# A change to a kernel

A Trainium2 kernel in raw Bass. Each change is traced through the code before it is run; then its result is given, and at the end why.

## The inputs

From the reference program:

~~~python
kernel_name = 'mk_gnn_ffn_d1_gnn_r8_c888c3'
~~~

The reference program's inputs, by name, type and shape:

~~~text
x: float32 [6250, 256]
src: int32 [100000]
dst: int32 [100000]
L0_gnn_W_dis: float32 [16, 256]
L0_ffn_Wr: float32 [256, 8]
L0_ffn_br: float32 [8]
L0_ffn_W1: float32 [8, 256, 256]
L0_ffn_b1: float32 [8, 256]
L0_ffn_g1: float32 [8, 256]
L0_ffn_be1: float32 [8, 256]
L0_ffn_m1: float32 [8, 256]
L0_ffn_v1: float32 [8, 256]
L0_ffn_W2: float32 [8, 256, 256]
L0_ffn_b2: float32 [8, 256]
L0_ffn_g2: float32 [8, 256]
L0_ffn_be2: float32 [8, 256]
L0_ffn_m2: float32 [8, 256]
L0_ffn_v2: float32 [8, 256]
L0_ffn_Wo: float32 [8, 256, 256]
L0_ffn_bo: float32 [8, 256]
~~~

## The kernel

This version passes the check below. Parts that the changes do not touch are left out, as marked.

~~~python
from contextlib import ExitStack
import concourse.bass as bass
from concourse import mybir
from concourse.alu_op_type import AluOpType as ALU
ACT = mybir.ActivationFunctionType
AX = mybir.AxisListType
F32 = mybir.dt.float32
F32R = mybir.dt.float32r
BF16 = mybir.dt.bfloat16
I32 = mybir.dt.int32
DVE_ENGINE = mybir.EngineType.DVE
PE_ENGINE = mybir.EngineType.PE
P = 128
def graph_mixture(nc, x, src, dst, w_dis, wr, br, bn1, bn2, w1, w2, wo, bo, out):
    N, D = x.shape
    E = src.shape[0]
    Q = w_dis.shape[0]
    NE = wr.shape[1]
    KC = D // P
    NB = -(-N // P)
    TAIL = N - (NB - 1) * P
    ROW = D + Q
    MW = D + 2
    MID = (NB // 2) * P
    LN_EPS, BN_EPS, DEN_EPS = 1e-5, 1e-3, 0.01
    PAD = float(1 << 20)
    H = 2
    TE = H * P
    NT = -(-E // TE)
    TC = -(-NT // P)
    FULL = (TC - 1) * P
    LAST = NT - 1 - FULL
    ETAIL = E - (NT - 1) * TE
    SB = 4
    SUB = SB * H
    STEPS = -(-(NT + NB - 1) // SB) * SB
    NBATCH = STEPS // SB
    RING = 4
    SW = 2 * SUB
    GB = 3
    NG = (NB - 4) // GB + 2
    SIZE = [2] + [GB] * (NG - 2) + [2]
# ... lines 43 to 51 stand in the diff
        return NB - 2 - GB * g if g < NG - 1 else 0
    def due(g):
        return LEAD if g == 0 else LEAD + NE * (g - 1) + 4
    xn_table = nc.dram_tensor("xn_table", [NB * P, ROW], F32)
    dst_rows = nc.dram_tensor("dst_rows", [NBATCH, SUB * P], BF16)
    step_rows = nc.dram_tensor("step_rows", [P, NBATCH * SW], I32)
    wl_rows = nc.dram_tensor("wl_rows", [3 * NE, P, KC * D], F32)
    table_ap, rows_ap, step_ap, wl_ap = xn_table.ap(), dst_rows.ap(), step_rows.ap(), wl_rows.ap()
    top = ExitStack()
    with top:
        def sem(name):
            return top.enter_context(nc.semaphore(name))
        def sb(ctx, name, shape, dt):
            return ctx.enter_context(nc.sbuf_tensor(name, shape, dt))
# ... lines 66 to 68 left out
        bank = [top.enter_context(nc.psum_tensor(f"bank{i}", [P, 512], F32)) for i in range(8)]
# ... lines 70 to 77 left out
        q_parts = sb(top, "q_parts", [P, NB * 3 * Q], BF16)
# ... lines 79 to 83 left out
        step = sb(top, "step", [P, RING, SW], I32)
        hot_t = sb(top, "hot_t", [P, 2, SUB * P], BF16)
        rows = sb(top, "rows", [P, RING, SUB, ROW], F32)
        assert (RING, SUB) == (XB, LC)
        step_dst = step[:].bitcast(F32)
        step_in, bc_in = [sem(f"step_in{r}") for r in range(RING)], [sem(f"bc_in{u}") for u in range(2)]
# ... lines 90 to 96 stand in the diff
        with ExitStack() as pa:
            iota_s = sb(pa, "iota_s", [P, STEPS], F32)
            limit = sb(pa, "limit", [P, STEPS], F32)
            over = sb(pa, "over", [P, STEPS], F32)
            ones = sb(pa, "ones", [P, P], F32)
            tri = sb(pa, "tri", [P, P], F32)
            dst_i = sb(pa, "dst_i", [P, TC, TE], I32)
            src_i = sb(pa, "src_i", [P, TC, TE], I32)
            dst_f = sb(pa, "dst_f", [P, TC, TE], F32)
            dst_r = sb(pa, "dst_r", [P, TC, TE], F32R)
            src_r = sb(pa, "src_r", [P, TC, TE], F32R)
            blk_i = sb(pa, "blk_i", [P, 2, TC], I32)
# ... lines 109 to 112 left out
            scan = sb(pa, "scan", [P, TC], F32)
            zero = sb(pa, "zero", [P, TC], F32)
            t_st = sb(pa, "t_st", [P, TC], F32)
            t_en = sb(pa, "t_en", [P, TC], F32)
            t_fs = sb(pa, "t_fs", [P, TC], F32R)
            flag = sb(pa, "flag", [P, 2], F32)
# ... lines 119 to 125 stand in the diff
            wd_in = sb(pa, "wd_in", [Q, D], F32)
            wd_t = sb(pa, "wd_t", [P, KC, Q], F32)
            par_in = sb(pa, "par_in", [2 * NE, 10, P], F32)
            par = sb(pa, "par", [P, 10, 2 * NE], F32)
            xt = sb(pa, "xt", [P, 2, 2 * KC * P], F32)
            stats = sb(pa, "stats", [P, LC, 6], F32)
# ... lines 132 to 136 left out
            bn_v = sb(pa, "bn_v", [P, 2, 2 * NE], F32)
# ... lines 138 to 145 left out
            rows_s, rows_d, msg_g = below[:, 0:ROW], over[:, 0:ROW], limit[:, 0:MW]
            prod_g = sb(pa, "prod_g", [P, Q], F32)
            e_g = sb(pa, "e_g", [P, 1], F32)
            hot_g = src_i[:].bitcast(F32).rearrange("p c e -> p (c e)")[:, 0:BG * P].rearrange("p (j e) -> p j e", e=P)
            g_idx, g_rows, g_used = sem("g_idx"), sem("g_rows"), sem("g_used")
            g_turn, g_dve, g_hot, g_mm = sem("g_turn"), sem("g_dve"), sem("g_hot"), sem("g_mm")
            NGB = NB // BG
            LG = 3 + 2 * NGB
            edges_in, small_in, x_in = sem("edges_in"), sem("small_in"), [sem(f"x_in{c}") for c in range(CH)]
            wd_here, par_here, wd_turned, wd_ready = sem("wd_here"), sem("par_here"), sem("wd_turned"), sem("wd_ready")
            cleared, consts, plain, zeroed = sem("cleared"), sem("consts"), sem("plain"), sem("zeroed")
            edges_f, dve_a = sem("edges_f"), sem("dve_a")
            n_ready, pref_done = sem("n_ready"), sem("pref_done")
            dprime, sel_ready, sel_used = sem("dprime"), sem("sel_ready"), sem("sel_used")
            evac, rowt_done, rowt_copied = sem("evac"), sem("rowt_done"), sem("rowt_copied")
            step_out, rows_out = sem("step_out"), sem("rows_out")
            part_done, bn_var, bn_sd = sem("part_done"), sem("bn_var"), sem("bn_sd")
            var_ready, sd_ready, rs_ready, xn_ready = sem("var_ready"), sem("sd_ready"), sem("rs_ready"), sem("xn_ready")
            xt_done, xt_copied, q_done, q_copied, q_split = sem("xt_done"), sem("xt_copied"), sem("q_done"), sem("q_copied"), sem("q_split")
            table_out = [sem(f"table_out{c}") for c in range(CH)]
            HW = 15
            raw_in_a = [sem(f"raw_in_a{n}") for n in range(HW)]
# ... lines 168 to 174 stand in the diff
            assert Q_AT <= NB * MW
# ... lines 176 to 182 stand in the diff
            LIMITS = len(edges_of_limits())
            def tiles(eng, body):
                value = eng.value_load(many[0:1, 0:1], min_val=0, max_val=1)
                with eng.If(value > 0):
# ... lines 187 to 191 left out
            def _(sp):
                def load_x(c):
                    if CHUNK[c] == 1:
                        sp.wait_ge(cleared, 3)
                        sp.dma_start(chunk_of(c)[0:TAIL, 0, 0:D], x[(NB - 1) * P:N, :]).then_inc(x_in[c], 16)
                    else:
                        sp.dma_start(chunk_of(c)[:, :, 0:D],
                                     x[FIRST[c] * P:(FIRST[c] + CHUNK[c]) * P, :].rearrange("(b p) d -> p b d", p=P)).then_inc(x_in[c], 16)
                def store_low(first, last):
# ... lines 201 to 221 stand in the diff
                store_low(0, HW)
# ... lines 223 to 230 stand in the diff
                sp.dma_start(flat[0:whole * P, :].rearrange("(c p) e -> p c e", p=P), rows_sb[:, 0:whole, :]).then_inc(rows_out, 16)
                sp.dma_start(flat[whole * P:STEPS, :], rows_sb[0:STEPS - whole * P, whole, :]).then_inc(rows_out, 16)
                sp.wait_ge(rows_out, 32)
                for k in range(2):
                    sp.dma_start(hot_t[:, k % 2, :], rows_ap[k, :].partition_broadcast(P)).then_inc(bc_in[k % 2], 16)
            @block.gpsimd
            def _(pool):
                nc.gpsimd.memset(dst_i[:, TC - 1, :], -int(PAD)).then_inc(cleared, 1)
                nc.gpsimd.memset(src_i[:, TC - 1, :], 0).then_inc(cleared, 1)
                nc.gpsimd.memset(ones[:], 1.0).then_inc(plain, 1)
                nc.gpsimd.memset(zero[:], 0.0).then_inc(plain, 1)
                nc.gpsimd.memset(chunk_of(CH - 1), 0.0).then_inc(cleared, 1)
# ... lines 243 to 247 left out
                nc.gpsimd.iota(iota_s[:], pattern=[[-1, STEPS]], base=STEPS - 1, channel_multiplier=0,
                               allow_small_or_imprecise_dtypes=True).then_inc(consts, 1)
                nc.gpsimd.iota(iota[:], pattern=[[1, P]], base=0, channel_multiplier=0,
                               allow_small_or_imprecise_dtypes=True).then_inc(consts, 1)
                nc.gpsimd.iota(lane[:], pattern=[[0, 1]], base=0, channel_multiplier=1,
                               allow_small_or_imprecise_dtypes=True).then_inc(consts, 1)
                for g, first, last in edges_of_limits():
                    top_block = NB - 1 if g == 0 else first_block(g - 1) - 1
                    nc.gpsimd.memset(limit[:, first:last], float(top_block - MID // P)).then_inc(consts, 1)
                pool.wait_ge(edges_in, 96)
                nc.gpsimd.tensor_scalar(src_r[:], src_i[:], -float(MID), None, ALU.add).then_inc(edges_f, 1)
                nc.gpsimd.tensor_scalar(dst_r[:], dst_i[:], -float(MID), None, ALU.add).then_inc(edges_f, 1)
                for u in range(HW):
                    w = wh[:, u % 3 * NE + u // 3, :]
                    pool.wait_ge(raw_in_a[u], 16)
                    nc.gpsimd.tensor_copy(w, raw_a[u]).then_inc(high_a, 1)
                    pool.wait_ge(high_a, u + 1)
# ... lines 265 to 270 stand in the diff
                    pool.sem_inc(g_turn, 1)
                    for a, c in ((src, src_c), (dst, dst_c)):
                        pool.dma_start(c[0:ne, :], a[bass.ds(t * P, ne)].rearrange("(p e) -> p e", e=1)).then_inc(g_idx, 16)
                    pool.wait_ge(g_idx, 32 * t + 32)
                    pool.sem_inc(g_turn, 1)
                    for c, rows_ in ((src_c, rows_s), (dst_c, rows_d)):
# ... lines 277 to 284 stand in the diff
                def deviations(c):
                    act.wait_ge(var_ready, c + 1)
                    A(sd[:, c, 0:CHUNK[c]], var[:, c, 0:CHUNK[c]], ACT.Sqrt).then_inc(sd_ready, 1)
                def turned(u):
                    c, i, n = PAIRS[u]
                    act.wait_ge(xt_done, u + 1)
                    after(act, q_done, u - 1)
                    nc.scalar.copy(xt[:, u % 2, 0:n * KC * P], bank[5 + u % 2][:, 0:n * KC * P]).then_inc(xt_copied, 1)
                def scores(c):
                    nb = CHUNK[c]
                    act.wait_ge(q_done, last_pair[c] + 1)
                    q = bank[7][:, 0:nb * Q].rearrange("p (b q) -> p b q", q=Q)
                    nc.scalar.mul(chunk_of(c)[:, 0:nb, D:ROW], q, 0.25).then_inc(q_copied, 1)
                def store_table(c):
# ... lines 299 to 304 stand in the diff
                    if i == 0:
                        act.wait_ge(rs_ready, c + 1)
# ... lines 307 to 317 stand in the diff
                        store_table(scored)
                        scored = None
                    if i == 2 and c >= 1:
                        scores(c - 1)
# ... lines 322 to 324 left out
                scores(CH - 2)
                turned(len(PAIRS) - 1)
                store_table(CH - 2)
                scores(CH - 1)
                store_table(CH - 1)
                act.wait_ge(low_out_a, 16 * HW)
# ... lines 331 to 345 stand in the diff
                        mm = nc.tensor.transpose(bank[1][:, n * 2 * NE:(n + 1) * 2 * NE], par_in[:, n, :], ident[0:2 * NE, 0:2 * NE])
                    mm.then_inc(part_done, 1)
                def prefixes():
                    pe.wait_ge(n_ready, 1)
                    nc.tensor.matmul(bank[2][:, 0:TC], tri[:], npair[:], start=True, stop=True)
                    nc.tensor.matmul(bank[2][:, TC:2 * TC], ones[:], npair[:], start=True, stop=True).then_inc(pref_done, 1)
# ... lines 352 to 357 left out
                def rows_turned():
                    pe.wait_ge(evac, 1)
                    for c in range(TC):
                        for h in range(H):
                            mm = nc.tensor.transpose(bank[c // 2][:, (c % 2 * H + h) * P:(c % 2 * H + h + 1) * P],
                                                     dclamp[:, h, c * P:(c + 1) * P], ident[:])
# ... lines 364 to 372 stand in the diff
                            mm = nc.tensor.transpose(bank[5 + u % 2][:, (j * KC + k) * P:(j * KC + k + 1) * P],
                                                     chunk_of(c)[:, i + j, k * P:(k + 1) * P], ident[:])
                    mm.then_inc(xt_done, 1)
                def score(u):
                    c, i, n = PAIRS[u]
# ... lines 378 to 382 left out
                    for j in range(n):
                        for k in range(KC):
                            mm = nc.tensor.matmul(bank[7][:, (i + j) * Q:(i + j + 1) * Q],
                                                  xt[:, u % 2, (j * KC + k) * P:(j * KC + k + 1) * P], wd_t[:, k, :],
                                                  start=(k == 0), stop=(k == KC - 1))
                    mm.then_inc(q_done, 1)
                for u in range(len(PAIRS) + 1):
                    if u < len(PAIRS):
# ... lines 391 to 400 stand in the diff
                        pe.wait_ge(dprime, 1)
                    if SEL <= u < SEL + TC:
                        selection(u - SEL)
                rows_turned()
# ... lines 405 to 412 left out
            def _(dve):
                done = [0]
                def link(ins):
                    done[0] += 1
                    ins.then_inc(dve_a, 1)
                    dve.wait_ge(dve_a, done[0])
                V = nc.vector
                def statistics(c):
                    nb = CHUNK[c]
                    dve.wait_ge(x_in[c], 16)
                    for j in range(nb):
                        last = V.bn_stats(stats[:, j, :], chunk_of(c)[:, j, 0:D])
                    link(last)
                    V.memset(dst_l[:], 0.0)
                    for j in range(nb):
                        last = V.bn_aggr(mv[:, c, j, :], stats[:, j, :])
                    link(last)
                    V.tensor_scalar(var[:, c, 0:nb], mv[:, c, 0:nb, 1], LN_EPS, None, ALU.add).then_inc(var_ready, 1)
                def inverse(c):
                    nb = CHUNK[c]
                    dve.wait_ge(sd_ready, c + 1)
                    link(V.reciprocal(rstd[:, c, 0:nb], sd[:, c, 0:nb]))
                    V.scalar_tensor_tensor(out=shift[:, c, 0:nb], in0=mv[:, c, 0:nb, 0], scalar=-1.0, in1=rstd[:, c, 0:nb],
                                           op0=ALU.mult, op1=ALU.mult).then_inc(rs_ready, 1)
                statistics(0)
                inverse(0)
                dve.wait_ge(wd_turned, 1)
# ... lines 440 to 462 stand in the diff
                link(V.tensor_tensor_scan(scan[:], pref[:, 1, :], zero[:], 0.0, ALU.add, ALU.add))
                link(V.tensor_scalar(flag[:, 0:1], scan[:, TC - 1:TC], float(STEPS), None, ALU.is_gt))
                link(V.tensor_tensor(scan[:], scan[:], pref[:, 1, :], ALU.subtract))
                link(V.tensor_tensor(t_st[:], scan[:], pref[:, 0, :], ALU.add))
# ... lines 467 to 490 stand in the diff
                    V.scalar_tensor_tensor(out=dclamp[:, h, 0:STEPS], in0=below[:], scalar=-float(P), in1=bank[2 + h][:, 0:STEPS],
                                           op0=ALU.mult, op1=ALU.add)
                link(V.memset(dclamp[:, :, STEPS:], -1.0))
                link(V.tensor_scalar(below[:], below[:], -float(MID // P), float(NB - 1 - MID // P), ALU.max, ALU.min))
                link(V.tensor_tensor(over[:], below[:], limit[:], ALU.subtract))
                link(V.tensor_tensor(below[:], below[:], limit[:], ALU.min))
                V.tensor_scalar(at[0:1].rearrange("p k s -> p (k s)"), below[0:1, :], float(MID // P), float(MW), ALU.add, ALU.mult)
                V.tensor_scalar(at[32:33].rearrange("p k s -> p (k s)"), below[32:33, :], float(MID // P), float(3 * Q), ALU.add, ALU.mult)
                link(V.tensor_reduce(flag[:, 1:2], over[:], AX.X, ALU.max))
                link(V.scalar_tensor_tensor(out=flag[:, 0:1], in0=flag[:, 1:2], scalar=0.5, in1=flag[:, 0:1], op0=ALU.is_gt, op1=ALU.max))
                V.tensor_copy(many[:], flag[:, 0:1])
# ... lines 502 to 522 stand in the diff
                V.tensor_copy(bo_s[32:32 + NE], bo_s[0:NE].bitcast(F32))
                V.tensor_tensor(bo_s[64:64 + NE], bo_sb[:], bo_s[0:NE].bitcast(F32), ALU.subtract)
                dve.wait_ge(bn_sd, 1)
                link(V.reciprocal(bn_v[:], bn_d[:]))
                link(V.tensor_tensor(bn_s[:], pv[:, :, 1, :], bn_v[:], ALU.mult))
                link(V.tensor_tensor(bn_c[:], pv[:, :, 0, :], pv[:, :, 3, :], ALU.subtract))
                link(V.tensor_tensor(bn_c[:], bn_c[:], bn_s[:], ALU.mult))
                V.tensor_tensor(bn_c[:], bn_c[:], pv[:, :, 2, :], ALU.add)
                for c in range(0, TC, 2):
                    dve.wait_ge(rowt_done, c + 2)
                    V.tensor_copy(rows_sb[:, c:c + 2, :], bank[c // 2][:].rearrange("p (c e) -> p c e", e=TE)).then_inc(rowt_copied, 1)
                dve.wait_ge(q_copied, CH)
# ... lines 535 to 541 stand in the diff
                dve.sem_inc(g_used, 1)
                def body(t, ne):
                    n = [0]
                    def link(ins):
                        n[0] += 1
                        ins.then_inc(g_dve, 1)
                        dve.wait_ge(g_dve, t * LG + n[0])
# ... lines 549 to 555 left out
                    for c in range(NGB):
                        for j in range(BG):
                            last = V.tensor_scalar(hot_g[0:ne, j, :], iota[0:ne, :], float(j * P), dst_l[0:ne, :], ALU.add, ALU.is_equal)
                        last.then_inc(g_hot, 1)
# ... lines 560 to 562 left out
                        for j in range(BG):
                            a = acc[:, (c * BG + j) * MW:(c * BG + j + 1) * MW]
                            last = V.tensor_tensor(a, a, bank[j][:, 0:MW], ALU.add)
# ... lines 566 to 569 left out
        with ExitStack() as pc:
# ... lines 571 to 602 left out
            hot_t_ready, qd_done, weights_ready = sem("hot_t_ready"), sem("qd_done"), sem("weights_ready")
            hot_ready, msg_ready, product, added = sem("hot_ready"), sem("msg_ready"), sem("product"), sem("added")
            raw_in, wl_out, high_w, low_w = [sem(f"raw_in{n}") for n in range(RV)], [sem(f"wl_out{n}") for n in range(RW)], sem("high_w"), sem("low_w")
            wl_in = [[sem(f"wl_in{n}{u}") for u in range(2)] for n in range(3)]
            tail_zero = sem("tail_zero")
            c_in, c_var, c_sd, c_xhat, c_xt, c_xtf = (sem(n) for n in ("c_in", "c_var", "c_sd", "c_xhat", "c_xt", "c_xtf"))
            c_split, c_lg, c_sub, c_exp, c_gate = (sem(n) for n in ("c_split", "c_lg", "c_sub", "c_exp", "c_gate"))
            c_gt, c_gtf, c_gs, c_bo, c_boa = (sem(n) for n in ("c_gt", "c_gtf", "c_gs", "c_bo", "c_boa"))
            mm_1, mm_2, mm_3 = sem("mm_1"), sem("mm_2"), sem("mm_3")
            relu_1, relu_2, hi_1, hi_2 = sem("relu_1"), sem("relu_2"), sem("hi_1"), sem("hi_2")
            split_1, split_2 = sem("split_1"), sem("split_2")
            gated, c_out, dve_c = sem("gated"), sem("c_out"), sem("dve_c")
# ... lines 615 to 630 left out
            def _(sp):
                def load_step(k):
                    if k >= NBATCH:
                        return
                    if k >= RING:
                        sp.wait_ge(weights_ready, k - RING + 1)
                        sp.wait_ge(hot_ready, (k - RING + 1) * SB)
                    sp.dma_start(step[:, k % RING, :], step_ap[:, k * SW:(k + 1) * SW]).then_inc(step_in[k % RING], 16)
# ... lines 639 to 649 left out
                def load_x(g):
                    nb, rows_g = SIZE[g], group_rows(g)
                    if g == 0:
                        sp.wait_ge(tail_zero, 1)
                    else:
                        sp.wait_ge(c_xt, 2 * g)
                        sp.wait_ge(c_lg, g)
                        sp.wait_ge(c_split, g)
                    sp.dma_start(xng[:, 0:nb, :], table_ap[rows_g, 0:D].rearrange("(b p) d -> p b d", p=P)).then_inc(c_in, 16)
                    if g == 0:
                        sp.dma_start(xg[:, 0, :], x[(NB - 2) * P:(NB - 1) * P, :]).then_inc(c_in, 16)
                        sp.dma_start(xg[0:TAIL, 1, :], x[(NB - 1) * P:N, :]).then_inc(c_in, 16)
                    else:
                        sp.dma_start(xg[:, 0:nb, :], x[rows_g, :].rearrange("(b p) d -> p b d", p=P)).then_inc(c_in, 16)
                def store(g):
                    sp.wait_ge(gated, NE * (g + 1))
                    if g == 0:
                        sp.dma_start(out[(NB - 2) * P:(NB - 1) * P, :], accv[:, NB - 2, 0:D]).then_inc(c_out, 16)
                        sp.dma_start(out[(NB - 1) * P:N, :], accv[0:TAIL, NB - 1, 0:D]).then_inc(c_out, 16)
# ... lines 669 to 671 left out
                def load_raw(v):
                    u, k = divmod(v, KC)
                    if u >= NW:
                        return
                    after(sp, low_w, v - RV + 1)
                    layer, expert = name(u)
                    sp.dma_start(raw[v % RV], (w1, w2, wo)[layer][expert][k * P:(k + 1) * P, :]).then_inc(raw_in[v % RV], 16)
# ... lines 679 to 711 left out
            def _(pool):
# ... lines 713 to 717 left out
            def _(pe):
                M = nc.tensor.matmul
                def q_of_destinations(k):
# ... lines 721 to 724 left out
                    _, block_at = nc.values_load_multi_w_load_instructions(
# ... lines 726 to 731 left out
                def messages(k, s):
# ... lines 733 to 735 left out
                    pe.wait_ge(msg_ready, (n + 1) * H)
# ... lines 737 to 861 left out
            def _(act):
                A = nc.scalar.activation
                def message(k, s):
# ... lines 865 to 869 left out
                    A(rows[:, r, s, 0:D], rows[:, r, s, 0:D], ACT.Copy, scale=rows[:, r, s, D:D + 1]).then_inc(msg_ready, 1)
# ... lines 871 to 879 left out
                def relu(layer, g, e, m, mm, done):
# ... lines 881 to 883 left out
                    A(h_f[:, m, 0:T], zed[m][:, 0:T], ACT.Relu, bias=bn_c[:, layer, 2 * e + m:2 * e + m + 1],
                      scale=bn_s[:, layer, 2 * e + m:2 * e + m + 1]).then_inc(done, 1)
# ... lines 886 to 960 left out
            def _(dve):
                V = nc.vector
                links = [0]
                def link(ins):
                    links[0] += 1
                    ins.then_inc(dve_c, 1)
                    dve.wait_ge(dve_c, links[0])
# ... lines 968 to 972 left out
                def weights(k):
# ... lines 974 to 977 left out
                    dve.wait_ge(gathered[r], 16 * SUB * (k // RING + 1))
# ... lines 979 to 983 left out
                    V.tensor_scalar(rows[:, r, :, D + 1], e_sc[:], -1.0, 0.0, ALU.mult, ALU.max).then_inc(weights_ready, 1)
# ... lines 985 to 991 left out
                def places(k):
                    _, block_at = nc.values_load_multi_w_load_instructions(
# ... lines 994 to 996 left out
                def add(k, s, block_at):
# ... lines 998 to 1001 left out
                    V.tensor_tensor(a, a, prod[s % 2][:, 0:MW], ALU.add).then_inc(added, 1)
                def residual(g, stage):
# ... lines 1004 to 1006 left out
                    if stage == 0:
                        dve.wait_ge(added, due(g) * SB if due(g) < NBATCH else STEPS)
# ... lines 1009 to 1011 left out
                    if stage == 1:
                        dve.wait_ge(c_in, 32 * g + 48)
                        for j in range(nb):
                            last = V.scalar_tensor_tensor(out=a[j], in0=a[j], scalar=accv[:, b + j, D:D + 1], in1=xg[:, j, :], op0=ALU.mult, op1=ALU.add)
                        link(last)
                    if stage == 2:
                        for j in range(nb):
                            last = V.scalar_tensor_tensor(out=a[j], in0=xng[:, j, :], scalar=accv[:, b + j, D + 1:D + 2], in1=a[j], op0=ALU.mult, op1=ALU.add)
                        link(last)
                        V.memset(var3[:, 0:1], 0.0)
                    if stage == 3:
                        for j in range(nb):
                            last = V.bn_stats(st3[:, j, :], a[j])
                        link(last)
                        V.memset(var3[:, 0:1], 0.0)
                        for j in range(nb):
                            last = V.bn_aggr(mv3[:, j, :], st3[:, j, :])
                        link(last)
                        V.tensor_scalar(var3[:, 0:nb], mv3[:, 0:nb, 1], LN_EPS, None, ALU.add).then_inc(c_var, 1)
                def norm(g):
# ... lines 1032 to 1034 left out
                    for j in range(nb):
                        last = V.tensor_scalar(xg[:, j, :], accv[:, b + j, 0:D], mv3[:, j, 0:1], rs3[:, j:j + 1], ALU.subtract, ALU.mult)
                    last.then_inc(c_xhat, 1)
                def split_x(g):
# ... lines 1039 to 1042 left out
                    V.tensor_tensor(xl[:, :, 0:T], xt_f[:, :, 0:T], xh[:, :, 0:T].bitcast(F32), ALU.subtract).then_inc(c_split, 1)
                def softmax_1(g):
# ... lines 1045 to 1050 left out
                    V.tensor_tensor(l, l, lmax[:, 0:nb].unsqueeze(2).broadcast_to([P, nb, NE]), ALU.subtract).then_inc(c_sub, 1)
                def softmax_2(g):
# ... lines 1053 to 1056 left out
                    V.tensor_tensor(gate[:, g % 2, 0:nb, :], lexp[:, 0:nb, :], lmax[:, 0:nb].unsqueeze(2).broadcast_to([P, nb, NE]), ALU.mult).then_inc(c_gate, 1)
# ... lines 1058 to 1064 left out
                def low_1(g, e, m):
# ... lines 1066 to 1070 left out
                    V.tensor_tensor(h_lo[:, 0, e % 2, m, 0:T], h_f[:, m, 0:T], h_hi[:, 0, e % 2, m, 0:T].bitcast(F32), ALU.subtract).then_inc(split_1, 1)
                def low_2(g, e, m):
                    T, tau = SIZE[g] * P, g * NE + e
                    dve.wait_ge(hi_2, 2 * tau + m + 1)
                    V.tensor_tensor(h_lo[:, 1, e % 2, m, 0:T], h_f[:, m, 0:T], h_hi[:, 1, e % 2, m, 0:T].bitcast(F32), ALU.subtract).then_inc(split_2, 1)
                def biased(g, part):
                    dve.wait_ge(c_bo, parts_before(g) + part + 1)
                    for j in range(2 * part, min(SIZE[g], 2 * part + 2)):
                        a = accv[:, first_block(g) + j, 0:D]
                        last = V.tensor_tensor(a, a, misc[:, j % 2 * D:(j % 2 + 1) * D], ALU.add)
                    last.then_inc(c_boa, 1)
                def finish(g, e):
# ... lines 1083 to 1086 left out
                    for j in range(SIZE[g]):
                        a = accv[:, first_block(g) + j, 0:D]
                        last = V.scalar_tensor_tensor(out=a, in0=total[j // 2][:, j % 2 * D:(j % 2 + 1) * D], scalar=gate[:, g % 2, j, e:e + 1],
                                                      in1=a, op0=ALU.mult, op1=ALU.add)
                    last.then_inc(gated, 1)
                def low_w_(u):
                    after(dve, wl_out[u % RW], 16 * (u // RW))
                    for v in range(KC * u, KC * (u + 1)):
# ... lines 1095 to 1097 left out
                        V.tensor_tensor(low[:, u % RW, cols], raw[v % RV], wh[:, layer * NE + expert, cols].bitcast(F32), ALU.subtract).then_inc(low_w, 1)
                one_hot_t(0)
                dve.wait_ge(step_in[0], 16)
# ... lines 1101 to 1106 left out
                for k in range(LEAD):
                    if k + 1 < RING:
                        dve.wait_ge(step_in[(k + 1) % RING], 16)
# ... lines 1110 to 1124 left out
                for slot in range(SLOTS + 1):
                    k = batch_of(slot)
                    one, two, _, four = (expert_of(slot, n) for n in range(4))
# ... lines 1128 to 1192 left out
~~~

## The check

Each version is built for the chip and then run in the instruction-level simulator with its race detector on. The run must end, and the outputs must be finite and agree with the reference within bounds. A version can fail by a data race, a semaphore race, a deadlock, NaN or inf, wrong values, a read of memory that it has not written, or a refusal by the build. The simulator fills memory that was never written with NaN and refuses most reads of bytes that still belong to an earlier tile.

## Change 1, to the kernel above

~~~diff
--- before.py
+++ after.py
@@ -43,9 +43,11 @@
     TOK = GB * P
     LEAD = 3
     LC, XB = 8, 4
-    CHUNK = [LC] * (NB // LC - 1) + [LC // 2, LC // 2, 1]
+    CHUNK = [LC // 2] * 2 + [LC] * (NB // LC - 2) + [LC // 2, LC // 2, 1]
     CH = len(CHUNK)
     FIRST = [sum(CHUNK[0:c]) for c in range(CH)]
+    XC = XB + 1
+    assert FIRST[XC] == XB * LC
     assert max(MID, N - MID) <= 1 << 12 and STEPS + NB <= 1 << 12
     assert STEPS <= 512 and sum(SIZE) == NB and sum(CHUNK) == NB and 0 < ETAIL <= TE
     def first_block(g):
@@ -90,7 +92,7 @@
         gathered = [sem(f"gathered{r}") for r in range(RING)]
         def gather_batch(pool, k):
             r = k % RING
-            pool.wait_ge(step_in[r], 16 * (k // RING + 1))
+            pool.wait_ge(step_in[r], 16 * (k // RING + 1) if k >= RING else 8)
             for s in range(SUB):
                 pool.indirect_dma_start(out=rows[:, r, s, :], out_offset=None, in_=table_ap,
                                         in_offset=bass.IndirectOffsetOnAxis(ap=step[:, r, s:s + 1], axis=0)).then_inc(gathered[r], 16)
@@ -119,7 +121,7 @@
             below = sb(pa, "below", [P, STEPS], F32)
             sels = sb(pa, "sels", [P, TC, STEPS], F32R)
             dclamp = sb(pa, "dclamp", [P, H, TC * P], F32)
-            dpos = dclamp[:].rearrange("p h (c e) -> p (h c e)", e=P).rearrange("p (c e) -> p c e", e=TE)
+            dpos = dclamp[:, 0, 0:TE]
             step_all = sb(pa, "step_all", [P, NBATCH, SW], I32)
             rows_sb = sb(pa, "rows_sb", [P, TC, TE], BF16)
             bo_sb = sb(pa, "bo_sb", [NE, D], F32)
@@ -168,7 +170,7 @@
             high_a, low_a, low_out_a = sem("high_a"), sem("low_a"), sem("low_out_a")
             raw_a = [acc[:, n * KC * D:(n + 1) * KC * D] for n in range(HW)]
             X_AT = HW * KC * D
-            ZERO_AT = 8 * KC * D
+            ZERO_AT = 11 * KC * D
             Q_AT = X_AT + (NB - XB * LC) * ROW
             x_end = acc[:, X_AT:Q_AT].rearrange("p (b r) -> p b r", r=ROW)
             q_left = [t[:].bitcast(F32).rearrange("p c e -> p (c e)")[:, 0:NB * Q].rearrange("p (b q) -> p b q", q=Q) for t in (dst_f, dst_i)]
@@ -176,7 +178,9 @@
             PAIRS = [(c, i, min(2, CHUNK[c] - i)) for c in range(CH) for i in range(0, CHUNK[c], 2)]
             last_pair = [max(u for u, p in enumerate(PAIRS) if p[0] == c) for c in range(CH)]
             def chunk_of(c):
-                return rows[:, c] if c < XB else x_end[:, FIRST[c] - XB * LC:FIRST[c] - XB * LC + CHUNK[c]]
+                if c < XC:
+                    return rows[:].rearrange("p c b r -> p (c b) r")[:, FIRST[c]:FIRST[c] + CHUNK[c]]
+                return x_end[:, FIRST[c] - XB * LC:FIRST[c] - XB * LC + CHUNK[c]]
             def edges_of_limits():
                 edge = [0] + [min(due(g) * SB, STEPS) for g in range(NG)] + [STEPS]
                 return [(g, edge[g], edge[g + 1]) for g in range(NG + 1) if edge[g] < edge[g + 1]]
@@ -201,21 +205,31 @@
                     for u in range(first, last):
                         sp.wait_ge(low_a, u + 1)
                         sp.dma_start(wl_ap[u % 3 * NE + u // 3], raw_a[u]).then_inc(low_out_a, 16)
-                load_x(0)
-                sp.dma_start(wd_in[:], w_dis).then_inc(wd_here, 16)
-                for m, a in enumerate((*bn1, *bn2)):
-                    sp.dma_start(par_in[:, m, :], a.rearrange("e (m p) -> (e m) p", p=P)).then_inc(par_here, 16)
-                load_x(1)
-                sp.wait_ge(cleared, 2)
-                for a, t in ((dst, dst_i), (src, src_i)):
+                def load_edges(a, t):
                     sp.dma_start(t[:, 0:TC - 1, :], a[0:FULL * TE].rearrange("(c p e) -> p c e", p=P, e=TE)).then_inc(edges_in, 16)
                     sp.dma_start(t[0:LAST, TC - 1, :], a[FULL * TE:(NT - 1) * TE].rearrange("(p e) -> p e", e=TE)).then_inc(edges_in, 16)
                     sp.dma_start(t[LAST:LAST + 1, TC - 1, 0:ETAIL], a[(NT - 1) * TE:E].rearrange("(p e) -> p e", p=1)).then_inc(edges_in, 16)
-                for c in range(2, CH):
+                def load_raw(first, last):
+                    for u in range(first, last):
+                        sp.dma_start(raw_a[u].rearrange("p (k h) -> p k h", k=KC),
+                                     (w1, w2, wo)[u % 3][u // 3].rearrange("(k p) h -> p k h", p=P)).then_inc(raw_in_a[u], 16)
+                load_x(0)
+                sp.dma_start(wd_in[:], w_dis).then_inc(wd_here, 16)
+                load_x(1)
+                load_x(2)
+                sp.wait_ge(cleared, 2)
+                load_edges(dst, dst_i)
+                load_x(3)
+                load_edges(src, src_i)
+                for m, a in enumerate((*bn1, *bn2)):
+                    sp.dma_start(par_in[:, m, :], a.rearrange("e (m p) -> (e m) p", p=P)).then_inc(par_here, 16)
+                load_x(4)
+                load_raw(0, 3)
+                load_x(5)
+                load_raw(3, 6)
+                for c in range(6, CH):
                     load_x(c)
-                for u in range(HW):
-                    sp.dma_start(raw_a[u].rearrange("p (k h) -> p k h", k=KC),
-                                 (w1, w2, wo)[u % 3][u // 3].rearrange("(k p) h -> p k h", p=P)).then_inc(raw_in_a[u], 16)
+                load_raw(6, HW)
                 sp.dma_start(bo_sb[:], bo).then_inc(small_in, 16)
                 sp.dma_start(wr_sb[:], wr.rearrange("(k p) e -> p k e", p=P)).then_inc(small_in, 16)
                 sp.dma_start(br_sb[:], br.partition_broadcast(P)).then_inc(small_in, 16)
@@ -223,8 +237,6 @@
                 sp.wait_ge(evac, 1)
                 sp.dma_start(step_ap, step_all[:].rearrange("p k w -> p (k w)")).then_inc(step_out, 16)
                 sp.wait_ge(step_out, 16)
-                for k in range(RING):
-                    sp.dma_start(step[:, k % RING, :], step_ap[:, k * SW:(k + 1) * SW]).then_inc(step_in[k % RING], 16)
                 sp.wait_ge(rowt_copied, -(-TC // 2))
                 flat = rows_ap.rearrange("k (s e) -> (k s) e", e=TE)
                 whole = STEPS // P
@@ -265,6 +277,8 @@
                     nc.gpsimd.tensor_tensor(raw_a[u].bitcast(F32R), raw_a[u], w.bitcast(F32), ALU.subtract).then_inc(low_a, 1)
                 for c in range(CH):
                     pool.wait_ge(table_out[c], 16)
+                pool.wait_ge(q_split, 1)
+                gather_batch(pool, 0)
                 pool.wait_ge(evac, 1)
                 def body(t, ne):
                     pool.wait_ge(g_used, t + 1)
@@ -277,8 +291,6 @@
                         pool.indirect_dma_start(out=rows_[0:ne, :], out_offset=None, in_=table_ap,
                                                 in_offset=bass.IndirectOffsetOnAxis(ap=c[0:ne, :], axis=0)).then_inc(g_rows, 16)
                 tiles(pool, body)
-                pool.wait_ge(q_split, 1)
-                gather_batch(pool, 0)
             @block.scalar
             def _(act):
                 A = nc.scalar.activation
@@ -299,6 +311,8 @@
                     act.wait_ge(q_copied, c + 1)
                     act.dma_start(table_ap[FIRST[c] * P:(FIRST[c] + CHUNK[c]) * P, :].rearrange("(b p) r -> p b r", p=P),
                                   chunk_of(c)).then_inc(table_out[c], 16)
+                AT = {0: (1,), 3: (2,), 7: (3,), 10: (4,), 14: (5,), 18: (6,), 20: (7, 8)}
+                assert sorted(sum(AT.values(), ())) == list(range(1, CH))
                 deviations(0)
                 scored = None
                 for u, (c, i, n) in enumerate(PAIRS):
@@ -307,11 +321,9 @@
                     for j in range(i, i + n):
                         last = A(chunk_of(c)[:, j, 0:D], chunk_of(c)[:, j, 0:D], ACT.Identity, bias=shift[:, c, j:j + 1], scale=rstd[:, c, j:j + 1])
                     last.then_inc(xn_ready, 1)
-                    if i == 4 and c < XB:
-                        deviations(c + 1)
-                    if i == 6 and c == XB:
-                        for n in range(XB + 1, CH):
-                            deviations(n)
+                    for n in AT.get(u, ()):
+                        deviations(n)
+                    if u == len(PAIRS) - 3:
                         act.wait_ge(bn_var, 1)
                         A(bn_d[:], bn_v[:], ACT.Sqrt).then_inc(bn_sd, 1)
                     if scored is not None:
@@ -331,15 +343,18 @@
                 A(acc[:, 0:ZERO_AT], ones[:, 0:1].broadcast_to([P, ZERO_AT]), ACT.Copy, scale=0.0).then_inc(zeroed, 1)
             @block.tensor
             def _(pe):
-                WARM, SEL = 1, 19
+                SEL = 18
                 pe.wait_ge(plain, 1)
                 pe.wait_ge(consts, 2)
-                for n in range(8):
-                    nc.tensor.matmul(bank[3][:], ones[:], ones[:, 0:1].broadcast_to([P, 512]), start=True, stop=True)
+                def active(n):
+                    for _ in range(n):
+                        nc.tensor.matmul(bank[3][:], ones[:], ones[:, 0:1].broadcast_to([P, 512]), start=True, stop=True)
+                active(5)
                 pe.wait_ge(wd_here, 16)
                 for k in range(KC):
                     mm = nc.tensor.transpose(bank[0][:, k * Q:(k + 1) * Q], wd_in[:, k * P:(k + 1) * P], ident[0:Q, 0:Q])
                 mm.then_inc(wd_turned, 1)
+                active(2)
                 def parameters():
                     pe.wait_ge(par_here, 16 * 10)
                     for n in range(10):
@@ -364,9 +379,13 @@
                         mm.then_inc(rowt_done, 1)
                 def turn(u):
                     c, i, n = PAIRS[u]
+                    if i == 0 and 2 <= c < XC:
+                        active(2)
+                    elif 1 <= u < SEL:
+                        nc.tensor.matmul(bank[3][:, 0:256], ones[:], ones[:, 0:1].broadcast_to([P, 256]), start=True, stop=True)
                     pe.wait_ge(xn_ready, u + 1)
                     after(pe, xt_copied, u - 1)
-                    if WARM <= u and not SEL <= u < SEL + TC:
+                    if u >= SEL + TC:
                         nc.tensor.matmul(bank[5 + u % 2][:, 0:256], ones[:], ones[:, 0:1].broadcast_to([P, 256]), start=True, stop=True)
                     for j in range(n):
                         for k in range(KC):
@@ -391,10 +410,10 @@
                         turn(u)
                     if u >= 1:
                         score(u - 1)
-                    if u == 4:
-                        parameters()
                     if u == 9:
                         prefixes()
+                    if u == 11:
+                        parameters()
                     if u == SEL - 1:
                         pe.wait_ge(edges_f, 2)
                         pe.wait_ge(bn_var, 1)
@@ -440,23 +459,24 @@
                 V.tensor_copy(wd_t[:].rearrange("p k q -> p (k q)"), bank[0][:, 0:KC * Q]).then_inc(wd_ready, 1)
                 statistics(1)
                 inverse(1)
-                dve.wait_ge(edges_in, 96)
-                link(V.tensor_copy(dst_f[:], dst_i[:]))
-                link(V.tensor_scalar(dpos, dst_f[:], 0.0, 2 * PAD, ALU.is_lt, ALU.mult))
-                link(V.tensor_tensor(dpos, dpos, dst_f[:], ALU.add))
-                V.tensor_reduce(blk_i[:, 0, :], dpos, AX.X, ALU.min)
-                link(V.tensor_reduce(blk_i[:, 1, :], dst_f[:], AX.X, ALU.max))
+                statistics(2)
+                dve.wait_ge(edges_in, 48)
+                end_f = dst_f[:, TC - 1, :]
+                link(V.tensor_copy(end_f, dst_i[:, TC - 1, :]))
+                link(V.tensor_scalar(dpos, end_f, 0.0, 2 * PAD, ALU.is_lt, ALU.mult))
+                link(V.tensor_tensor(dpos, dpos, end_f, ALU.add))
+                V.tensor_reduce(blk_i[:, 0, TC - 1:TC], dpos, AX.X, ALU.min)
+                V.tensor_reduce(blk_i[:, 1, :], dst_i[:], AX.X, ALU.max)
+                inverse(2)
+                statistics(3)
+                link(V.tensor_reduce(blk_i[:, 0, 0:TC - 1], dst_i[:, 0:TC - 1, :], AX.X, ALU.min))
                 link(V.tensor_scalar(blk_j[:], blk_i[:], 7, None, ALU.arith_shift_right))
                 link(V.tensor_copy(blk_f[:], blk_j[:]))
                 link(V.tensor_scalar(blk_f[:, 1, :], blk_f[:, 1, :], -1.0, 1.0, ALU.max, ALU.add))
                 link(V.tensor_tensor(npair[:], blk_f[:, 1, :], blk_f[:, 0, :], ALU.subtract))
                 V.tensor_scalar(npair[:], npair[:], 0.0, None, ALU.max).then_inc(n_ready, 1)
-                statistics(2)
-                inverse(2)
-                dve.wait_ge(part_done, 1)
-                link(V.tensor_copy(par[:].rearrange("p a b -> p (a b)"), bank[1][:, 0:160]))
-                pv = par[:].rearrange("p (l n) m -> p l n m", l=2)
-                V.tensor_scalar(bn_v[:], pv[:, :, 4, :], BN_EPS, None, ALU.add).then_inc(bn_var, 1)
+                inverse(3)
+                statistics(4)
                 dve.wait_ge(pref_done, 1)
                 dve.wait_ge(plain, 2)
                 link(V.tensor_copy(pref[:].rearrange("p a c -> p (a c)"), bank[2][:, 0:2 * TC]))
@@ -467,24 +487,48 @@
                 V.scalar_tensor_tensor(out=t_fs[:], in0=blk_f[:, 0, :], scalar=-float(MID // P), in1=t_st[:],
                                        op0=ALU.add, op1=ALU.subtract).then_inc(dprime, 1)
                 link(V.tensor_tensor(t_en[:], t_st[:], npair[:], ALU.add))
-                statistics(3)
-                inverse(3)
-                statistics(4)
                 inverse(4)
-                for c in range(XB + 1, CH):
-                    statistics(c)
-                for c in range(XB + 1, CH):
-                    inverse(c)
+                statistics(5)
                 dve.wait_ge(consts, 5 + LIMITS)
                 for c in range(TC):
+                    if c == 2:
+                        inverse(5)
                     if c >= 1:
                         dve.wait_ge(sel_ready, c)
-                    link(V.tensor_scalar(below[:], iota_s[:], t_en[:, c:c + 1], None, ALU.is_lt))
+                    link(V.scalar_tensor_tensor(out=below[:], in0=iota_s[:], scalar=t_en[:, c:c + 1], in1=ones[:, 0:1].broadcast_to([P, STEPS]),
+                                                op0=ALU.is_lt, op1=ALU.mult))
                     V.scalar_tensor_tensor(out=sels[:, c, :], in0=iota_s[:], scalar=t_st[:, c:c + 1], in1=below[:],
                                            op0=ALU.is_ge, op1=ALU.mult).then_inc(sel_ready, 1)
+                for c in range(XC + 1, CH):
+                    statistics(c)
+                inverse(XC + 1)
+                dve.wait_ge(part_done, 1)
+                link(V.tensor_copy(par[:].rearrange("p a b -> p (a b)"), bank[1][:, 0:160]))
+                pv = par[:].rearrange("p (l n) m -> p l n m", l=2)
+                V.tensor_scalar(bn_v[:], pv[:, :, 4, :], BN_EPS, None, ALU.add).then_inc(bn_var, 1)
+                def split_q(b, q, done):
+                    qp = q_parts[:].rearrange("p (b t q) -> p b t q", t=3, q=Q)[:, b]
+                    rest, keep = (t[:, b] for t in q_left)
+                    link(V.tensor_copy(qp[:, :, 0, :], q))
+                    link(V.tensor_tensor(rest, q, qp[:, :, 0, :], ALU.subtract))
+                    link(V.tensor_copy(qp[:, :, 1, :], rest))
+                    link(V.tensor_tensor(keep, rest, qp[:, :, 1, :], ALU.subtract))
+                    V.tensor_copy(qp[:, :, 2, :], keep).then_inc(q_split, 1)
+                    dve.wait_ge(q_split, done)
+                dve.wait_ge(edges_f, 2)
+                dve.wait_ge(q_copied, XC)
+                split_q(slice(0, XB * LC), rows[:].rearrange("p c b r -> p (c b) r")[:, :, D:ROW], 1)
+                for c in range(XC + 2, CH):
+                    inverse(c)
                 dve.wait_ge(sel_used, TC)
                 steps_of = step_all[:].rearrange("p k (a s h) -> p k a s h", a=2, h=H)
                 in_steps = lambda a: a.rearrange("p (k s) -> p k s", s=SB)
+                near = step[:].rearrange("p k (a s h) -> p k a s h", a=2, h=H)
+                for h in range(H):
+                    last = V.tensor_scalar(near[:, :, 0, :, h], in_steps(bank[h][:, 0:STEPS])[:, 0:RING], float(MID), None, ALU.add)
+                link(last)
+                for r in range(RING):
+                    dve.sem_inc(step_in[r], 8)
                 link(V.tensor_tensor(below[:], iota_s[:], bank[4][:, 0:STEPS], ALU.add))
                 for h in range(H):
                     V.tensor_scalar(steps_of[:, :, 0, :, h], in_steps(bank[h][:, 0:STEPS]), float(MID), None, ALU.add)
@@ -502,21 +546,13 @@
                 link(V.tensor_scalar(flag[:, 1:2], flag[:, 0:1], 16384.0, None, ALU.mult))
                 for h in range(H):
                     V.tensor_scalar(steps_of.bitcast(F32)[:, :, 1, :, h], in_steps(dclamp[:, h, 0:STEPS]), flag[:, 1:2], float(P), ALU.add, ALU.min)
+                    V.tensor_scalar(near.bitcast(F32)[:, :, 1, :, h], in_steps(dclamp[:, h, 0:STEPS])[:, 0:RING], flag[:, 1:2], float(P), ALU.add, ALU.min)
                 for h in range(H):
                     last = V.tensor_scalar(dclamp[:, h, 0:STEPS], dclamp[:, h, 0:STEPS], flag[:, 1:2], float(P), ALU.add, ALU.min)
                 last.then_inc(evac, 1)
-                def split_q(b, q, done):
-                    qp = q_parts[:].rearrange("p (b t q) -> p b t q", t=3, q=Q)[:, b]
-                    rest, keep = (t[:, b] for t in q_left)
-                    link(V.tensor_copy(qp[:, :, 0, :], q))
-                    link(V.tensor_tensor(rest, q, qp[:, :, 0, :], ALU.subtract))
-                    link(V.tensor_copy(qp[:, :, 1, :], rest))
-                    link(V.tensor_tensor(keep, rest, qp[:, :, 1, :], ALU.subtract))
-                    V.tensor_copy(qp[:, :, 2, :], keep).then_inc(q_split, 1)
-                    dve.wait_ge(q_split, done)
-                dve.wait_ge(edges_f, 2)
-                dve.wait_ge(q_copied, XB)
-                split_q(slice(0, XB * LC), rows[:].rearrange("p c b r -> p (c b) r")[:, :, D:ROW], 1)
+                dve.wait_ge(evac, 1)
+                for r in range(RING):
+                    dve.sem_inc(step_in[r], 8)
                 dve.wait_ge(small_in, 48)
                 link(V.memset(bo_s[:].bitcast(F32), 0.0))
                 link(V.tensor_copy(bo_s[0:NE], bo_sb[:]))
@@ -535,7 +571,7 @@
                 split_q(slice(XB * LC, NB), x_end[:, :, D:ROW], 2)
                 dve.wait_ge(low_out_a, 16 * HW)
                 V.memset(acc[:, ZERO_AT:X_AT], 0.0)
-                for c in range(XB, CH):
+                for c in range(XC, CH):
                     dve.wait_ge(table_out[c], 16)
                 link(V.memset(acc[:, X_AT:], 0.0))
                 dve.wait_ge(zeroed, 1)
~~~

### Trace

1. The diff, in order.
- CHUNK is redrawn, XC = XB + 1 is added with an assert.
- `gather_batch` waits for 8 on `step_in[r]` when k < RING.
- `dpos` shrinks to `dclamp[:, 0, 0:TE]`.
- ZERO_AT goes from 8 to 11 units of KC*D in `acc`.
- `chunk_of` maps c < XC onto flattened `rows`.
- SP load order: `dst`, load_x(3), `src`, then the parameters, with raw loads interleaved. The copy of `step_ap` into `step` goes.
- Pool gathers batch 0 before `evac`.
- ACT uses the AT map for `deviations`.
- PE: `active`, filler matmuls on bank[3], SEL = 18, `parameters` at u == 11.
- DVE: `edges_in` wait of 48, split block reductions, reordered statistics, `near` writes to `step`, `sem_inc` of 8, early `split_q`.

2. Constants. AT covers 1..8 and the assert wants 1..CH-1, so CH = 9, NB // 8 = 6, and CHUNK = 4,4,8,8,8,8,4,4,1, sum 49. FIRST = 0,4,8,16,24,32,40,44,48, so FIRST[5] = 32 = XB*LC. The assert holds. PAIRS has 25 entries: c0 0-1, c1 2-3, c2 4-7, c3 8-11, c4 12-15, c5 16-19, c6 20-21, c7 22-23, c8 24. Flattened `rows` holds blocks 0..31 as chunks 0..4, and chunks 5..8 start at offset 0 of `x_end`.

3. Early gather: can it overwrite `rows[:, 0]` while in use? That slot holds chunks 0 and 1. Pool waits `table_out[c]` for every c, then `q_split` 1. Each store follows `q_copied`, which follows the score matmuls and transposes. The DVE read of columns D:ROW precedes the increment of `q_split`. All readers are behind it.

4. Indices for that gather: `near[:, :, 0, :, h]` is [P,4,4], from the first RING batches of bank[h], the same values as `steps_of`. `link(last)` waits for completion before `dve.sem_inc(step_in[r], 8)`, so value 8 means indices written. The later write goes to the a = 1 half, disjoint from the indices that Pool reads. Value 16 follows `dve.wait_ge(evac, 1)`, behind the in-order Vector writes. Can a later 16-count DMA satisfy an early wait? `load_step(4)` waits `weights_ready`, which needs batch 0's gather, so the DMA count starts from 16 and reaches 32. Closed.

5. Deadlock, early pairs. ACT u = 0 needs var_ready 2, from statistics(1), which follows inverse(0) and `wd_turned`; PE gives the latter before the loop. ACT u = 3 needs var_ready 3, from statistics(2), placed before the edge wait. ACT u = 7 needs statistics(3), which follows inverse(2), whose sd_ready 3 came at u = 3. DVE waits `pref_done` after inverse(3) and statistics(4); PE gives it at u = 9 with chunk 3 already normalisable. ACT u = 10 needs var_ready 5, already issued.

6. Deadlock, later pairs. At c == 2 inverse(5) needs deviations(5) at ACT u = 14, which needs rs_ready 5 from inverse(4). PE at u = 17 waits `bn_var` after turn(17) and score(16). DVE needs inverse(6), so deviations(6) at ACT u = 18. ACT reaches it with turned(16) done; xt_done 17 came from PE u = 16. scores(4) at u = 17 needs q_done 16, from PE u = 16. `part_done` came at u = 11. Then `q_copied` 5 is scores(4), and inverse(7), inverse(8) need ACT u = 20, which has rs_ready 7. No cycle in the printed lines. The bank[7] wait in `score` is in lines left out.

7. PSUM. `parameters` writes bank[1]; DVE reads it before `bn_var`, and PE passes `bn_var` at u = 17 before selection at 18. bank[2] is read before `dprime`. The filler on bank[3] applies for u < 18 only, before the selection. No other engine reads bank[3] then. Closed.

8. Chunk-specific buffers. ZERO_AT = 5632 is below X_AT = 7680; ACT clears 0:5632 and DVE 5632:7680, both after `low_out_a` 240. X_AT on is cleared after `table_out` of chunks 5..8, exactly those in `x_end`. `dpos` takes 256 columns of a `dclamp` row, TC*P wide, enough for TC ≥ 2.

9. Edge loads. `load_edges(dst, dst_i)` issues three DMAs, each +16 on `edges_in`. `load_x(3)` follows with no wait, since CHUNK[3] = 8. `load_edges(src, src_i)` issues three more, each +16 on the same `edges_in`. SP waits on nothing between them. DVE formerly waited for 96, all six. Now `dve.wait_ge(edges_in, 48)` precedes `V.tensor_copy(end_f, dst_i[:, TC - 1, :])` and the reductions of `dst_i[:]`.

10. Can 48 be met without all of `dst`? The three `src` transfers also give 48. The last `dst` DMA is one partition, `t[LAST:LAST + 1, ...]`, and the first covers 128 partitions. The Trainium skill's DMA page states that completion is not FIFO per issuing engine, and that two DMAs in flight sharing one semaphore let a later one's early increments fill the count. With, say, two `dst` DMAs landed (32) and the one-partition `src` one landed (16), the count is 48 with a `dst` piece in flight.

11. Does something else hold `src` back? `sp.wait_ge(cleared, 2)` stands before both. The DVE wait comes after inverse(1) and statistics(2); x loads 0..2 say nothing of the `dst` loads. DVE signals nothing that SP awaits between the two sets. So increments of both sets are concurrent with the wait. The other multi-DMA waits printed are for totals: `small_in` 48 of three, `par_here` 160 of ten, Pool's `edges_in` 96. Chunks and raw slots have a semaphore each. The 48 is the one partial count.

12. Remaining DVE edge lines. `blk_i[:, 1, :]` from int32 gives the maximum with padding negative; `blk_i[:, 0, 0:TC - 1]` covers the chunks without padding. `split_q` overwrites `dst_i` only after `edges_f` 2, Pool's reads. Values are right if `dst` has landed.

13. Weighing. Dependencies, banks and the new `step_in` counting close. The fault is the wait for 48 on a semaphore which six unordered DMAs raise: different increments can meet it. The same gap would leave `dst_i` reads unordered with the loads, but its root is the semaphore count, present on every schedule as an ambiguous wait. The forecast is a semaphore race reported at `edges_in`; a data race on `dst_i` is the second reading. A pass remains possible if the detector takes one queue's completions as ordered.

Verdict before the run: it fails with a semaphore race (chance of passing: 24 in 100).

### Result

The version failed with a semaphore race.

~~~text
SemaphoreRace: DVE (I-1080) waits for semaphore $117 edges_in >= 48, which can be met by SP (I-57) (incremented it to 16), SP (I-58) (incremented it to 32), SP (I-59) (incremented it to 48) and also by SP (I-61) (incremented it to 64), SP (I-62) (incremented it to 80), SP (I-63) (incremented it to 96): on hardware the wait may pass after either.
~~~

## Trying a fix

Steps 9 to 11 found this fault. The message's DVE wait, `edges_in` >= 48, is met by the `dst` loads (I-57 to I-59) or by counts from the `src` loads (I-61 to I-63). The two sets need separate semaphores, each awaited at its total of 48.

~~~diff
--- before.py
+++ after.py
@@ -155,4 +155,5 @@
             LG = 3 + 2 * NGB
             edges_in, small_in, x_in = sem("edges_in"), sem("small_in"), [sem(f"x_in{c}") for c in range(CH)]
+            src_in = sem("src_in")
             wd_here, par_here, wd_turned, wd_ready = sem("wd_here"), sem("par_here"), sem("wd_turned"), sem("wd_ready")
             cleared, consts, plain, zeroed = sem("cleared"), sem("consts"), sem("plain"), sem("zeroed")
@@ -206,8 +207,8 @@
                         sp.wait_ge(low_a, u + 1)
                         sp.dma_start(wl_ap[u % 3 * NE + u // 3], raw_a[u]).then_inc(low_out_a, 16)
-                def load_edges(a, t):
-                    sp.dma_start(t[:, 0:TC - 1, :], a[0:FULL * TE].rearrange("(c p e) -> p c e", p=P, e=TE)).then_inc(edges_in, 16)
-                    sp.dma_start(t[0:LAST, TC - 1, :], a[FULL * TE:(NT - 1) * TE].rearrange("(p e) -> p e", e=TE)).then_inc(edges_in, 16)
-                    sp.dma_start(t[LAST:LAST + 1, TC - 1, 0:ETAIL], a[(NT - 1) * TE:E].rearrange("(p e) -> p e", p=1)).then_inc(edges_in, 16)
+                def load_edges(a, t, here):
+                    sp.dma_start(t[:, 0:TC - 1, :], a[0:FULL * TE].rearrange("(c p e) -> p c e", p=P, e=TE)).then_inc(here, 16)
+                    sp.dma_start(t[0:LAST, TC - 1, :], a[FULL * TE:(NT - 1) * TE].rearrange("(p e) -> p e", e=TE)).then_inc(here, 16)
+                    sp.dma_start(t[LAST:LAST + 1, TC - 1, 0:ETAIL], a[(NT - 1) * TE:E].rearrange("(p e) -> p e", p=1)).then_inc(here, 16)
                 def load_raw(first, last):
                     for u in range(first, last):
@@ -219,7 +220,7 @@
                 load_x(2)
                 sp.wait_ge(cleared, 2)
-                load_edges(dst, dst_i)
+                load_edges(dst, dst_i, edges_in)
                 load_x(3)
-                load_edges(src, src_i)
+                load_edges(src, src_i, src_in)
                 for m, a in enumerate((*bn1, *bn2)):
                     sp.dma_start(par_in[:, m, :], a.rearrange("e (m p) -> (e m) p", p=P)).then_inc(par_here, 16)
@@ -267,5 +268,6 @@
                     top_block = NB - 1 if g == 0 else first_block(g - 1) - 1
                     nc.gpsimd.memset(limit[:, first:last], float(top_block - MID // P)).then_inc(consts, 1)
-                pool.wait_ge(edges_in, 96)
+                pool.wait_ge(edges_in, 48)
+                pool.wait_ge(src_in, 48)
                 nc.gpsimd.tensor_scalar(src_r[:], src_i[:], -float(MID), None, ALU.add).then_inc(edges_f, 1)
                 nc.gpsimd.tensor_scalar(dst_r[:], dst_i[:], -float(MID), None, ALU.add).then_inc(edges_f, 1)
~~~

Each edge semaphore now receives exactly three increments of 16, and every printed wait asks for all 48, so no other increment can stand in. Pool still awaits all six loads before its conversions. The patch adds one semaphore to a kernel that already uses many, and a left-out wait on `edges_in` for 96 would deadlock. A later race around the early gather or `step_in` may have been hidden, but the counts traced there close. Chance of passing: 77 in 100.

The patched version failed with a data race.

~~~text
RaceCondition: Single-core race (core 0)
WRITE(dclamp) without proper synchronization with prior op READ(dclamp) which is DVE instruction #187, but this WRITE is only synchronized with DVE instructions through #185.
Prior Instruction I-1303 : DVE TensorScalarPtr out=[dt.float32@step_set+8:[[64, 128], [16, 4], [2, 4]]] in=[dt.float32@dclamp_set:[[1024, 128], [1, 16]], dt.float32@flag_set+1:[[2, 128], [1, 1]], 128] op0=AluOpType.add reverse0=False op1=AluOpType.min reverse1=False apply_transpose=False is_tensor_scalar_addr=False is_scalar_tensor_tensor=False is_tensor_tensor_scan=False negate_second_output=False 
[cut]
~~~

### A second try, on top of the first

The wait on `edges_in` is no longer reported: the first fault is gone and one that it hid shows. I-1303, DVE #187, is the `near` write added by the change: its output starts at `step` + 8, the a = 1 half, and it reads 16 columns of `dclamp` at h = 0. The next loop overwrites `dclamp[:, h, 0:STEPS]` in place with no wait between, so that WRITE is ordered only through #185, likely the linked `flag[:, 1:2]` product that stands before both loops. The report is cut before the later instruction. Queue order does not cover this read before the overwrite. A repair must wait for the reads' completion: a `link` on the last `near` write, between the loops, covers both halves. The first `near` loop already has one.

~~~diff
--- before.py
+++ after.py
@@ -549,5 +549,6 @@
                 for h in range(H):
                     V.tensor_scalar(steps_of.bitcast(F32)[:, :, 1, :, h], in_steps(dclamp[:, h, 0:STEPS]), flag[:, 1:2], float(P), ALU.add, ALU.min)
-                    V.tensor_scalar(near.bitcast(F32)[:, :, 1, :, h], in_steps(dclamp[:, h, 0:STEPS])[:, 0:RING], flag[:, 1:2], float(P), ALU.add, ALU.min)
+                    last = V.tensor_scalar(near.bitcast(F32)[:, :, 1, :, h], in_steps(dclamp[:, h, 0:STEPS])[:, 0:RING], flag[:, 1:2], float(P), ALU.add, ALU.min)
+                link(last)
                 for h in range(H):
                     last = V.tensor_scalar(dclamp[:, h, 0:STEPS], dclamp[:, h, 0:STEPS], flag[:, 1:2], float(P), ALU.add, ALU.min)
~~~

The added `link` makes Vector wait for the second `near` write, and with it the earlier reads of `dclamp`, before the in-place overwrite. `link` keeps its own running count, so later waits on `dve_a` stay right, and nothing else is awaited, so no cycle arises. The remaining risk is another race further on, such as one around the early gather from `step` or the early `split_q`; the orders traced there close. Chance of passing: 76 in 100.

The patched version passed the check.

The run shows that the added `link` orders the `dclamp` read and that no third fault follows; the patched version was not run on a chip. Both patches cure their faults. The early `dst` reductions stay. Vector gives up running on from the `near` writes into the overwrites, and Pool's `dst` conversion still awaits `src`. The run with both patches is the one pass: the first alone failed with the data race, and the second was not run alone. The printed lines show no further place to mend.

## Why change 1 failed

The deciding rule is in the Trainium skill's DMA page: completion is not FIFO per issuing engine, and DMAs in flight on one semaphore can fill each other's count. The kernel before the change waited for 96, the total of all six loads, which only all of them can give.

By the skill page a chip could be harmed too: DVE could reduce parts of `dst_i` that have not arrived and derive wrong block bounds. No chip run is shown.

The second fault is of another kind: the race detector refused an overwrite by one Vector instruction of bytes that an earlier Vector instruction reads, with no semaphore wait to show that the read is complete. No run shows whether a chip would meet this fault. The kernel before the change had no `near` read of `dclamp`. Its `steps_of` reads stood before the same overwrites without a wait and passed, and no run shows why those were accepted.

The trace in hindsight. The forecast named the fault that the first run reported. Step 10 decided it, with steps 9 and 11 ruling out any order between the two sets.

Step 11 is false in "The other multi-DMA waits printed are for totals" and "The 48 is the one partial count". `dve.wait_ge(c_in, 32 * g + 48)` and `pool.wait_ge(g_idx, 32 * t + 32)` are also running counts. For `c_in` the printed `load_x(g)` gates each later group on `c_xt`, `c_lg` and `c_split`.

Step 13's "Dependencies, banks and the new `step_in` counting close" did not hold for dependencies. Step 4 followed what the second `near` loop writes, but not its read of `dclamp`, which the next loop overwrites. The second run reported that pair.

Step 8's 5632 and 7680 rest on KC*D = 512. Step 6 rests partly on left-out lines: the call of `turned` in the ACT loop and the first lines of `score`.

The patched version keeps the early gather, the `sem_inc` pairs and the new orders. Its pass settles the deadlock, bank and `step_in` doubts for the simulator only.

To carry over. When a wait on a semaphore shared by several DMAs asks for a partial count, check every increment outside the awaited set. Each must be ordered after the wait or after the increments that the wait counts; if one is ordered after neither, the count does not name which loads have landed. When a change adds a read of a buffer, also look for the next overwrite of it and for the wait between the two, on the same engine as well.
